# A change to a kernel

A Trainium2 kernel in raw Bass. Each change is traced through the code before it is run; then its result is given, and at the end why.

## The inputs

From the reference program:

~~~python
kernel_name = 'mk_seq_postln_d2_jaxref_r8_af3cf1'
~~~

The reference program's inputs, by name, type and shape:

~~~text
L0_attn_hidden_states: float32 [2, 1024, 128]
L0_attn_in_proj_w: float32 [512, 128]
L0_attn_conv_w: float32 [256, 4]
L0_attn_conv_b: float32 [256]
L0_attn_out_proj_w: float32 [128, 256]
L0_attn_log_dt: float32 [256]
L0_attn_A_re: float32 [256, 16]
L0_attn_A_im: float32 [256, 16]
L0_attn_C_re: float32 [256, 16]
L0_attn_C_im: float32 [256, 16]
L0_attn_D_skip: float32 [256]
L0_ffn_router_w: float32 [128, 64]
L0_ffn_router_b: float32 [64]
L0_ffn_w1: float32 [64, 128, 32]
L0_ffn_b1: float32 [64, 32]
L0_ffn_w2: float32 [64, 32, 128]
L0_ffn_b2: float32 [64, 128]
L0_ffn_sw1: float32 [2, 128, 256]
L0_ffn_sb1: float32 [2, 256]
L0_ffn_sw2: float32 [2, 256, 128]
L0_ffn_sb2: float32 [2, 128]
L1_attn_norm1_w: float32 [128]
L1_attn_norm2_w: float32 [128]
L1_attn_g_wq: float32 [128, 128]
L1_attn_g_kv_down: float32 [128, 32]
L1_attn_g_k_up: float32 [32, 32]
L1_attn_g_v_up: float32 [32, 32]
L1_attn_g_wo: float32 [128, 128]
L1_attn_l_wq: float32 [128, 128]
L1_attn_l_wk: float32 [128, 32]
L1_attn_l_wv: float32 [128, 32]
L1_attn_l_wo: float32 [128, 128]
L1_ffn_Wr: float32 [128, 8]
L1_ffn_br: float32 [8]
L1_ffn_W1: float32 [8, 128, 512]
L1_ffn_W2: float32 [8, 512, 128]
~~~

## The kernel

This version passes the check below. Parts that the changes do not touch are left out, as marked.

~~~python
import numpy as np
from contextlib import ExitStack
import concourse.bass as bass
from concourse import mybir
B, L, DM = 2, 1024, 128
T = B * L
CH = 512
NCH = T // CH
DIN, NST = 256, 16
MH = DIN // 128
Q = 32
NJ = L // Q
GC = 8
NG = MH * 32 // GC
E1, H1, ES, HS1 = 64, 32, 2, 256
KB1 = E1 * H1 // 128
KBS = ES * HS1 // 128
E2, FF2 = 8, 512
H, KVH, HD, LAT, WIN = 16, 4, 8, 32, 32
QL = 128 - WIN
NL = -(-L // QL)
LP = WIN + NL * QL
NQT = L // 128
NT = T // 128
AREA = 33000
EPS_LN, EPS_RMS = 1e-5, 1e-6
MAGIC = 12582912.0
TWO_PI = 6.283185
C1, C2 = 6.28125, 0.0019350051879882812
C3 = 2 * np.pi - C1 - C2
LOG_EXP = "natural_log_exp_and_others"
LOG2E, LN2H, LN2L = 1.4426950408889634, 0.693359375, -2.12194440e-4
K_Q31, K_MRE, K_MIM, K_LROW, K_JROW, K_SEL = 0, 1, 2, 3, 36, 68
K_MEAN, K_HEAD, K_DEN, K_ID, K_CAUS, K_BAND, K_N = 72, 200, 328, 456, 584, 712, 808
def constants():
# ... lines 36 to 66 left out
    first = np.tile(np.arange(E2, 0, -1, dtype=np.float32), (128, NT))
# ... lines 68 to 72 left out
def lay_out(x):
# ... lines 74 to 115 left out
    a["r2_b"] = np.tile(x["L1_ffn_br"], (128, 1))
# ... lines 117 to 119 left out
    return {k: np.ascontiguousarray(v) for k, v in a.items()}
def spread(ap, axis, n):
    dims = [list(d) for d in ap.ap]
    return bass.AP(tensor=ap.tensor, offset=ap.offset, ap=dims[:axis] + [[0, n]] + dims[axis:])
def build(nc, dram, out, stages=99):
    f32, f32r, bf16, i32 = (mybir.dt.float32, mybir.dt.float32r, mybir.dt.bfloat16, mybir.dt.int32)
    ALU, ACT, AX = mybir.AluOpType, mybir.ActivationFunctionType, mybir.AxisListType
    ADD, SUB, MUL = ALU.add, ALU.subtract, ALU.mult
    stack = ExitStack()
    def sem(name):
        return stack.enter_context(nc.semaphore(name))
    def sb(name, shape, dt=f32):
        return stack.enter_context(nc.sbuf_tensor(name, shape, dt))
    with stack:
        cst = sb("cst", [128, K_N])
        X = sb("X", [128, T])
# ... lines 136 to 141 left out
        two = [stack.enter_context(nc.psum_tensor(f"banks{i}", [128, 2, CH], f32)) for i in range(4)]
        bank = [two[i // 2][:, i % 2, :] for i in range(8)]
# ... lines 144 to 146 left out
        with nc.sbuf_tensor("arena", [128, AREA], f32) as arena:
            pass
        def place(at, *shape, dt=f32):
            n = int(np.prod(shape))
            words = n // (2 if dt == bf16 else 1)
            assert at + words <= AREA, (at, shape)
            v = arena[:, at:at + words]
            if dt != f32:
                v = v.bitcast(dt)
            names = "abcd"[:len(shape)]
            return v.rearrange(f"p ({' '.join(names)}) -> p {' '.join(names)}",
                               **{k: s for k, s in zip(names, shape)})
        def place_half(at, *shape):
            names = "abcd"[:len(shape)]
            n = int(np.prod(shape))
            assert at + n <= AREA and at % 8 == 0, (at, shape)
            with ExitStack() as here:
                if at:
                    here.enter_context(nc.sbuf_tensor(f"below_{len(halves)}", [128, at], f32))
                v = here.enter_context(nc.sbuf_tensor(f"half_{len(halves)}", [128, n], f32r))
                halves.append(v)
            return v[:, :].rearrange(f"p ({' '.join(names)}) -> p {' '.join(names)}",
                                     **{k: s for k, s in zip(names, shape)})
        halves = []
        def halve(eng, high, low, value, done):
            link(eng, eng.tensor_copy(high, value))
            eng.tensor_tensor(low, value, high.bitcast(f32), SUB).then_inc(done, 1)
        def product(pe, o, w, x, start, stop):
            (wh, wl), (xh, xl) = w, x
            pe.matmul(o, wh, xh, start=start, stop=False)
            pe.matmul(o, wh, xl, start=False, stop=False)
            return pe.matmul(o, wl, xh, start=False, stop=stop)
        def const(at, n, rows=128):
            return cst[0:rows, at:at + n]
        chain = {}
        def link(eng, ins):
            s = chain[eng.engine]
            s[1] += 1
            ins.then_inc(s[0], 1)
            eng.wait_ge(s[0], s[1])
# ... lines 187 to 197 left out
        def tok(c):
            return slice(c * CH, (c + 1) * CH)
        def xn_tok(c):
            return xn[:, c // 2, WIN + c % 2 * CH:WIN + (c % 2 + 1) * CH]
        def pe_norm(pe, k, rms):
            if not rms:
                for c in range(NCH):
                    pe.wait_ge(resid_ready, NCH * resid_index[k] + c + 1)
                    pe.matmul(bank[c][:, :], const(K_MEAN, 128), X[:, tok(c)], start=True, stop=True)\
                        .then_inc(mean_ready, 1)
            for c in range(NCH):
                pe.wait_ge(square_ready, NCH * k + c + 1)
                pe.matmul(bank[4 + c][:, :], const(K_MEAN, 128), sq[:, tok(c)], start=True, stop=True)\
                    .then_inc(var_ready, 1)
        def act_norm(act, k, rms):
# ... lines 213 to 223 left out
            for c in range(NCH):
                act.wait_ge(var_ready, NCH * k + c + 1)
                link(act, act.activation(y0[:, tok(c)], bank[4 + c][:, :], ACT.Ln,
                                         bias=eps[:, rms:rms + 1]))
                act.activation(y0[:, tok(c)], y0[:, tok(c)], ACT.Exp, scale=-0.5).then_inc(guess_ready, 1)
        def rsqrt_step(dve, guess, square, tmp, eps_value):
            link(dve, dve.scalar_tensor_tensor(tmp, guess, -0.5, guess, MUL, MUL))
            link(dve, dve.scalar_tensor_tensor(tmp, square, eps_value, tmp, ADD, MUL))
            link(dve, dve.scalar_tensor_tensor(guess, tmp, 1.5, guess, ADD, MUL))
        def dve_norm(dve, k, rms):
            if not rms:
                for c in range(NCH):
                    dve.wait_ge(mean_ready, ln_index[k] * NCH + c + 1)
                    dve.tensor_tensor(dev[:, tok(c)], X[:, tok(c)], bank[c][:, :], SUB).then_inc(dev_ready, 1)
            for c in range(NCH):
                dve.wait_ge(guess_ready, NCH * k + c + 1)
# ... lines 240 to 258 left out
        EU = place(at, 64, 32); at += 2048
        EV = place(at, 64, 32); at += 2048
        F1 = place(at, 64, Q + 1); at += 64 * (Q + 1)
        F2 = place(at, 64, Q + 1); at += 64 * (Q + 1)
        TP = place(at, 64, Q); at += 2048
# ... lines 264 to 278 left out
        kd = nc.dram_tensor("taps", (4, 64, 64), f32, kind="Internal").ap()
# ... lines 280 to 317 left out
            def to_states(k):
                m, c0 = k // 4, GC * (k % 4)
                pe.wait_ge(xq_ready, m + 1)
                if k >= 2:
                    pe.wait_ge(uv_used, k - 1)
                for w, b0 in ((EU, 0), (EV, 2)):
                    for c in range(GC):
                        for g in range(4):
                            r = slice(32 * g, 32 * g + 32)
                            ins = pe.matmul(bank[b0 + k % 2][r, 64 * c:64 * c + 64], w[r, 32 * m + c0 + c, :],
                                            xq[r, m, :, c0 + c], start=True, stop=True)
                ins.then_inc(uv_ready, 1)
# ... lines 330 to 363 left out
        def lookup(act, n, dst, src, func, **kw):
            act.wait_ge(tables, n)
            act.activation(dst, src, func, **kw).then_inc(looked_up, 1)
        def act_ssm(act):
            for n in range(2 * MH * NCH):
                m, c = n // NCH, n % NCH
                act.wait_ge(xz_ready, n + 1)
                if m < MH:
                    d = xpad[:, m, c // 2, 3 + c % 2 * CH:3 + (c % 2 + 1) * CH]
                    if n == 0:
                        act.wait_ge(tables, 4)
                    act.activation(d, bank[n % 4][:, :], ACT.Copy).then_inc(xz_out, 1)
                else:
                    act.activation(sz[:, m - MH, tok(c)], bank[n % 4][:, :], ACT.Silu).then_inc(xz_out, 1)
# ... lines 378 to 399 left out
        def to_turns(dve, f, w, k):
            link(dve, dve.tensor_scalar(k, w, 1 / (2 * np.pi), MAGIC, MUL, ADD))
            link(dve, dve.tensor_scalar(k, k, MAGIC, None, SUB))
            for part in (C1, C2, C3):
                link(dve, dve.scalar_tensor_tensor(w, k, -part, w, MUL, ADD))
            return dve.tensor_scalar(f, w, 1 / (2 * np.pi), None, MUL)
        def wrap(dve, v, k):
            link(dve, dve.tensor_scalar(k, v, MAGIC, MAGIC, ADD, SUB))
            link(dve, dve.tensor_tensor(v, v, k, SUB))
        def dve_tables(dve):
# ... lines 410 to 436 left out
            link(dve, dve.tensor_scalar(k1, v1, MAGIC, MAGIC, ADD, SUB))
            dve.tensor_tensor(v1, v1, k1, SUB).then_inc(tables, 1)
            dve.memset(xpad[:, :, :, 0:3], 0.0).then_inc(tables, 1)
            dve.wait_ge(tables, 4)
# ... lines 441 to 449 left out
            def cmul(re, im, ar, ai, br, bi, conj):
                link(dve, dve.tensor_tensor(t1, ar, br, MUL))
                link(dve, dve.tensor_tensor(t2, ai, bi, MUL))
                link(dve, dve.tensor_tensor(re, t1, t2, ADD if conj else SUB))
                link(dve, dve.tensor_tensor(t1, ai, br, MUL))
                link(dve, dve.tensor_tensor(t2, ar, bi, MUL))
                link(dve, dve.tensor_tensor(im, t1, t2, SUB if conj else ADD))
# ... lines 457 to 474 left out
            lrow = spread(const(K_LROW, Q + 1), 1, 64)
            dve.tensor_tensor(m2, spread(A2, 2, Q + 1), lrow, MUL).then_inc(tables, 1)
            link(dve, dve.tensor_tensor(v2, spread(FR2, 2, Q + 1), lrow, MUL))
            link(dve, dve.tensor_scalar(s2, v2, MAGIC, MAGIC, ADD, SUB))
            dve.tensor_tensor(v2, v2, s2, SUB).then_inc(tables, 1)
            jrow = spread(const(K_JROW, NJ), 1, 64)
            link(dve, dve.tensor_tensor(sin_j, spread(FR2, 2, NJ), jrow, MUL))
            link(dve, dve.tensor_scalar(cos_j, sin_j, MAGIC, MAGIC, ADD, SUB))
            dve.tensor_tensor(sin_j, sin_j, cos_j, SUB).then_inc(tables, 1)
            dve.wait_ge(looked_up, 8)
            link(dve, dve.scalar_tensor_tensor(h2, h2, -2.0, h2, MUL, MUL))
# ... lines 486 to 502 left out
        def act_tables(act):
            a1, f1, v1 = (w[:, 0:1024].rearrange("p (c n) -> p c n", n=NST) for w in tmpw[:3])
            mag1, s1, h1 = (w[:, 1024:2048].rearrange("p (c n) -> p c n", n=NST) for w in tmpw[:3])
            lookup(act, 1, SN2, FR2, ACT.Sin, scale=TWO_PI)
            lookup(act, 1, SH2, FR2, ACT.Sin, scale=TWO_PI / 2)
            lookup(act, 3, s1, v1, ACT.Sin, scale=TWO_PI)
            lookup(act, 3, h1, v1, ACT.Sin, scale=TWO_PI / 2)
            lookup(act, 3, mag1, a1, ACT.Exp, scale=q31)
        def act_tables2(act):
            v2, m2, s2, h2 = (w.rearrange("p (c l) -> p c l", l=Q + 1) for w in tmpw)
            lookup(act, 6, m2, m2, ACT.Exp)
            lookup(act, 6, s2, v2, ACT.Sin, scale=TWO_PI)
            lookup(act, 6, h2, v2, ACT.Sin, scale=TWO_PI / 2)
            act.wait_ge(tables, 7)
            act.activation(cos_j, sin_j, ACT.Sin, scale=TWO_PI / 2).then_inc(looked_up, 1)
            act.wait_ge(looked_up, 9)
            act.activation(sin_j, sin_j, ACT.Sin, scale=TWO_PI).then_inc(looked_up, 1)
        def dve_ssm(dve):
            dve.wait_ge(taps_out, 16)
# ... lines 522 to 567 left out
        def act_ssm2(act):
            for n in range(MH * B):
                m, b = n // B, n % B
                act.wait_ge(conv_done, n + 1)
                o = u[:, m, L * b:L * b + L]
                act.activation(o, o, ACT.Silu, bias=ssm_col[:, 6 * m + 4:6 * m + 5]).then_inc(u_ready, 1)
            for k in range(NG):
                m, c0 = k // 4, GC * (k % 4)
                act.wait_ge(y_ready, k + 1)
                act.activation(ysb[:, m, :, c0:c0 + GC],
                               bank[4 + k % 2][:, :].rearrange("p (c t) -> p t c", c=GC), ACT.Copy).then_inc(y_copied, 1)
# ... lines 579 to 604 left out
        before = [sum(kb < KB1 for c, kb in steps1[:n]) for n in range(len(steps1) + 1)]
# ... lines 606 to 617 left out
        def sp_moe1(sp):
            names = [n for n in wts]
            for n in names:
                sp.dma_start(wts[n][:, :], dram[n]).then_inc(m1_in, 16)
            sp.wait_ge(y_ready, NG)
            sp.dma_start(m1_w2, dram["m1_w2"].rearrange("p (a b) -> p a b", b=128)).then_inc(late_in, 16)
            sp.dma_start(sel1_f, dram["sel1"].rearrange("p (a b) -> p a b", b=128)).then_inc(late_in, 16)
# ... lines 625 to 632 left out
            def turn(g):
                if g == 0:
                    pe.wait_ge(cw_ready, 1)
                if g >= 2:
                    pe.wait_ge(cwt_split, g - 1)
                for t in range(4 * g, 4 * g + 4):
                    ins = pe.transpose(bank[3 + g % 2][:, 128 * (t % 4):128 * (t % 4) + 128],
                                       cw2[:, t].rearrange("p a e -> p (a e)"), const(K_ID, 128))
                ins.then_inc(cwt_ready, 1)
# ... lines 642 to 698 left out
        def low_half(eng, n):
            kb = steps1[n][1]
            if kb < KB1:
                eng.wait_ge(high_done, before[n] + 1)
            else:
                eng.wait_ge(silu_done, n + 1)
            if n >= 3:
                eng.wait_ge(down_done, n - 2)
            high, low = h_halves[n % 3]
            eng.tensor_tensor(low, (hidw if kb < KB1 else hid)[n % 3], high.bitcast(f32), SUB)\
                .then_inc(split_done, 1)
        def act_moe1(act):
            act.wait_ge(soft_in, 2)
            act.activation(logits, logits, ACT.Exp).then_inc(soft_out, 1)
            for n in range(len(steps1) + 1):
                if n < len(steps1):
# ... lines 715 to 727 left out
                    ins.then_inc(silu_done, 1)
                if n >= 1 and steps1[n - 1][1] < KB1:
                    m = n - 1
                    act.wait_ge(scaled, before[m] + 1)
# ... lines 732 to 734 left out
        def dve_moe1(dve):
            dve.wait_ge(m1_in, 16 * len(wts))
            for h in range(2):
                dve.wait_ge(route_ready, h + 1)
                ins = dve.tensor_tensor(logits[:, 8 * h:8 * h + 8], bank[h][:, :].rearrange("p (t e) -> p t e", e=E1),
                                        spread(wts["r1_b"][:, :], 1, 8), ADD)
                if h == 0:
                    link(dve, ins)
            ins.then_inc(soft_in, 1)
            dve.wait_ge(soft_in, 1)
            link(dve, dve.tensor_reduce(rowv[:, 0], logits, AX.X, ALU.max))
            dve.tensor_tensor(logits, logits, spread(rowv[:, 0], 2, E1), SUB).then_inc(soft_in, 1)
            link(dve, dve.memset(cwt[64:96, :], 1.0))
            dve.wait_ge(soft_out, 1)
# ... lines 749 to 753 left out
            link(dve, ins)
            link(dve, dve.tensor_tensor(kept, logits, kept, SUB))
            link(dve, dve.tensor_reduce(rowv[:, 1], kept, AX.X, ADD))
            link(dve, dve.reciprocal(rowv[:, 2], rowv[:, 1]))
            link(dve, dve.tensor_tensor(cw2[:, :, 0], kept, spread(rowv[:, 2], 2, E1), MUL))
            dve.tensor_copy(cw2[:, :, 1], cw2[:, :, 0]).then_inc(cw_ready, 1)
            for g in range(NCH):
# ... lines 761 to 763 left out
                link(dve, dve.tensor_copy(o, w[:, :]))
                dve.tensor_tensor(o[64:128], w[64:128, :], o[64:128].bitcast(f32), SUB).then_inc(cwt_split, 1)
            def result(c):
                dve.wait_ge(m1_out, c + 1)
                dve.tensor_tensor(X[:, tok(c)], X[:, tok(c)], bank[6 + c % 2][:, :], ADD).then_inc(resid_ready, 1)
            N = len(steps1)
            for n in range(N + 5):
                if n < N and steps1[n][1] < KB1:
                    dve.wait_ge(silu_done, n + 1)
                    dve.wait_ge(spread_ready, before[n] + 1)
# ... lines 774 to 779 left out
                if n - 5 in last_of:
                    result(last_of.index(n - 5))
        q9 = [place(8448 * b, H, NL * QL, dt=bf16) for b in range(B)]
        k9 = [place(16896 + 2176 * b, KVH, LP, dt=bf16) for b in range(B)]
        vt = place(21248, B * NL, KVH, 32)
        rope = place(24064, 2, L + CH)
        parts = [place(27136 + 768 * n, 3, CH, dt=bf16) for n in range(3)]
        rot = [work[:, CH * n:CH * n + CH] for n in range(5)]
        rot2, rtm = work[:, CH * 5:CH * 6], work[:, CH * 6:CH * 7]
        rsq = [work[:, CH * n:CH * n + CH] for n in (7, 8)]
        rgs = [work[:, CH * n:CH * n + CH] for n in (9, 10)]
        lat = work[0:LAT, CH * 12:CH * 16]
        RING = 6
        probs = [work[:, 2 * CH * n:2 * CH * n + 2 * CH] for n in range(RING)]
        osb = [work[:, CH * n:CH * n + CH] for n in (12, 13)]
        onrm = [work[:, CH * n:CH * n + CH] for n in (14, 15)]
        rec, rec2 = place(29440, CH), place(27136, CH)
        q_dram = [nc.dram_tensor(f"q_parts{n}", (3, 128, T), bf16, kind="Internal").ap() for n in range(2)]
        k_dram = [nc.dram_tensor(f"k_parts{n}", (3, 32, T), bf16, kind="Internal").ap() for n in range(2)]
        lat_ready, lat_copied, v_ready, v_copied = (sem(n) for n in ("lat_ready", "lat_copied", "v_ready", "v_copied"))
        rope_in, pr_ready, rot_ready, rsq_ready, ms_ready, gs_ready, parts_ready = (
            sem(n) for n in ("rope_in", "pr_ready", "rot_ready", "rsq_ready", "ms_ready", "gs_ready", "parts_ready"))
        parts_out = [sem(f"parts_out{n}") for n in range(3)]
        in9 = [sem(f"relayout_in{b}") for b in range(B)]
        pads = sem("pads")
        normed9, high_ready, rest_ready, mid_ready = (
            sem(n) for n in ("item_normed", "high_ready", "rest_ready", "mid_ready"))
        x_in = place(30000, T)
        x_kept, x_added = sem("x_kept"), sem("x_added")
        def pool_attn(pool):
            pool.wait_ge(x_split, NCH)
            pool.wait_ge(normed, 2 * NCH)
            for b in range(B):
                link(pool, pool.memset(arena[64:128, 8448 * b:8448 * b + 8448], 0.0))
                link(pool, pool.memset(arena[64:128, 16896 + 2176 * b:16896 + 2176 * b + 2176], 0.0))
                pool.memset(k9[b][0:64, :, 0:WIN], 0.0)
                pool.memset(k9[b][0:64, :, WIN + L:LP], 0.0)
                pool.memset(q9[b][0:64, :, L:NL * QL], 0.0).then_inc(pads, 1)
                pool.wait_ge(pads, b + 1)
            for c in range(NCH):
                pool.tensor_copy(x_in[:, tok(c)], X[:, tok(c)]).then_inc(x_kept, 1)
            pool_parts(pool, 0)
            for c in range(NCH):
                pool.wait_ge(x_kept, c + 1)
                pool.wait_ge(normed, NCH * 3 + c + 1)
                pool.tensor_tensor(X[:, tok(c)], X[:, tok(c)], x_in[:, tok(c)], ADD).then_inc(x_added, 1)
            pool_parts(pool, 1)
        def pool_parts(pool, n):
            for i in range(NIT + 1):
                if i < NIT:
                    j = NIT * n + i
                    pool.wait_ge(high_ready, j + 1)
                    pool.tensor_tensor(rot[i], rot[i], parts[slot_of[j]][:, 0], SUB).then_inc(rest_ready, 1)
                if i >= 1:
                    j = NIT * n + i - 1
                    pool.wait_ge(mid_ready, j + 1)
                    pool.tensor_tensor(parts[slot_of[j]][:, 2], rot[i - 1], parts[slot_of[j]][:, 1], SUB)\
                        .then_inc(parts_ready, 1)
        scores_ready, exp_done, masked, pv_done, guessed = (
            sem(n) for n in ("scores_ready", "exp_done", "masked", "pv_done", "den_guessed"))
        osb_ready, den_ready, on_ready, wo_ready, added = (
            sem(n) for n in ("osb_ready", "den_ready", "on_ready", "wo_ready", "added"))
        NIT = 1 + NCH
        sends = [KVH if i == 0 else 1 for i in range(NIT)] * 2
        slot_of = [j % 3 for j in range(2 * NIT)]
        def sent(j):
            return 16 * sum(sends[m] for m in range(j + 1) if slot_of[m] == slot_of[j])
        def item_banks(i):
            return [(4, 5), (2, 3), (0, 1), (2, 3), (0, 1)][i]
        def sp_attn(sp, n):
            if n == 0:
                sp.wait_ge(normed, 2 * NCH)
            else:
                sp.wait_ge(parts_ready, NIT)
            sp.dma_start(rope, dram["rope"][n]).then_inc(rope_in, 16)
            for i in range(NIT):
# ... lines 856 to 865 left out
                if i in (2, 4):
# ... lines 867 to 869 left out
                    sp.wait_ge(pads, b + 1)
                    if n == 1 and b == 0:
                        sp.wait_ge(pv_done, UG)
                    for a in range(3):
                        for c in range(3):
# ... lines 875 to 879 left out
        def v_tiles(n):
            return [(b, i) for b in range(B) for i in range(NL if n else NQT)]
        def pe_proj(pe, n):
            kv, q = (wts["g_kv"], wts["g_q"]) if n == 0 else (wts["l_kv"], wts["l_q"])
# ... lines 884 to 892 left out
            for t, (b, i) in enumerate(v_tiles(n)):
                l = lat[:, (NQT * b + i) * 128:(NQT * b + i) * 128 + 128] if n == 0 else xn[:, b, QL * i:QL * i + 128]
                ins = pe.matmul(bank[t // 16][:, 32 * (t % 16):32 * (t % 16) + 32], l, kv[:, 64:96],
                                start=True, stop=True)
# ... lines 897 to 913 left out
            def mean_square(i):
                j = NIT * n + i
                pe.wait_ge(rsq_ready, j + 1)
                if i >= 2:
                    pe.wait_ge(normed9, j - 1)
                pe.matmul(bank[6 + i % 2][:, :], const(K_HEAD, 128), rsq[i % 2], start=True, stop=True)\
                    .then_inc(ms_ready, 1)
# ... lines 921 to 927 left out
        def act_proj(act, n):
# ... lines 929 to 932 left out
            def squares(i):
                j = NIT * n + i
                act.wait_ge(rot_ready, j + 1)
                if i >= 2:
                    act.wait_ge(ms_ready, j - 1)
                act.activation(rsq[i % 2], rot[i], ACT.Square).then_inc(rsq_ready, 1)
            def part(i, m):
                j = NIT * n + i
                act.wait_ge((normed9, rest_ready)[m], j + 1)
                if m == 0 and j >= 3:
                    act.wait_ge(parts_out[slot_of[j]], sent(j - 3))
                act.activation(parts[slot_of[j]][:, m], rot[i], ACT.Copy).then_inc((high_ready, mid_ready)[m], 1)
            squares(0)
            squares(1)
            for i in range(NIT + 2):
                if i < NIT:
# ... lines 949 to 952 left out
                    link(act, act.activation(rgs[i % 2], bank[6 + i % 2][:, :], ACT.Ln, bias=eps[:, 1:2]))
                    act.activation(rgs[i % 2], rgs[i % 2], ACT.Exp, scale=-0.5).then_inc(gs_ready, 1)
                if i + 2 < NIT:
                    squares(i + 2)
# ... lines 957 to 960 left out
        def dve_proj(dve, n):
            if n == 1:
                dve.wait_ge(pv_done, UG)
            link(dve, dve.memset(vt, 1.0))
            if n == 1:
# ... lines 966 to 975 left out
            def rotate(i):
                j = NIT * n + i
                b0, b1 = item_banks(i)
                at = L if i == 0 else (i - 1) % 2 * CH
                dve.wait_ge(pr_ready, j + 1)
                if n:
                    dve.wait_ge(parts_ready, NIT)
                r = rot[i]
                link(dve, dve.tensor_tensor(r, bank[b0][:, :], rope[:, 0, at:at + CH], MUL))
                link(dve, dve.tensor_tensor(rot2, bank[b1][:, :], rope[:, 1, at:at + CH], MUL))
                dve.tensor_tensor(r, r, rot2, ADD).then_inc(rot_ready, 1)
            def finish(i):
                j = NIT * n + i
                r = rot[i]
                dve.wait_ge(gs_ready, j + 1)
                rsqrt_step(dve, rgs[i % 2], bank[6 + i % 2][:, :], rtm, EPS_RMS)
                dve.tensor_tensor(r, r, rgs[i % 2], MUL).then_inc(normed9, 1)
# ... lines 993 to 998 left out
        def tiles(n):
            if n == 0:
                return [(b, t, t + 1) for b in range(B) for t in range(NQT)]
            return [(b, t, 1) for b in range(B) for t in range(NL)]
        def units(n):
            return [(o, kt) for o, (b, t, nk) in enumerate(tiles(n)) for kt in range(nk)]
        UG, UL = len(units(0)), len(units(1))
        width = (128, QL)
        base_u, base_o = (0, UG), (0, len(tiles(0)))
        def ends(n):
            return {u: o for u, (o, kt) in enumerate(units(n)) if kt == tiles(n)[o][2] - 1}
        D_COPY, D_DEN, D_GUESS, D_NORM, D_OUT = 2, 3, 4, (3, 4), (6, 6)
        def wo_group(n, o):
            b, t, _ = tiles(n)[o]
            per = 4 if n == 0 else 5
            w = width[n]
            count = NQT if n == 0 else NL
            first = t // per * per
            full = t % per == per - 1 or t == count - 1
            g = sum(1 for m in range(o) if wo_full(n, m))
            return (t % per) * w, full, (L * b + first * w, min(L * b + (t + 1) * w, L * b + L)), g
        def wo_full(n, o):
            b, t, _ = tiles(n)[o]
            per = 4 if n == 0 else 5
            return t % per == per - 1 or t == (NQT if n == 0 else NL) - 1
        def pe_core(pe, n):
            U, E, TL, w = units(n), ends(n), tiles(n), width[n]
            wo = wts["g_o" if n == 0 else "l_o"]
            def scores(u, hp):
                o, kt = U[u]
                b, t, _ = TL[o]
                if hp == 0 and kt == 0 and t == 0:
                    pe.wait_ge(in9[b], 18 * 16 * (n + 1))
                if u == 0:
                    pe.wait_ge(parts_ready, NIT * (n + 1))
                else:
                    pe.wait_ge(exp_done, 2 * (base_u[n] + u) + hp - 1)
                k0 = WIN + 128 * kt if n == 0 else QL * t
                for kv in (2 * hp, 2 * hp + 1):
                    out_ = bank[kv][:, 0:4 * w].rearrange("p (h q) -> p h q", h=4)
                    ins = pe.matmul(out_, k9[b][:, kv, k0:k0 + 128],
                                    q9[b][:, 4 * kv:4 * kv + 4, w * t:w * t + w], start=True, stop=True)
                ins.then_inc(scores_ready, 1)
            def values(u):
                o, kt = U[u]
                b, t, nk = TL[o]
                if kt == nk - 1:
                    pe.wait_ge(masked, 2 * (base_o[n] + o + 1))
                else:
                    pe.wait_ge(exp_done, 2 * (base_u[n] + u + 1))
                if kt == 0 and o >= 2:
                    pe.wait_ge(osb_ready, base_o[n] + o - 1)
                tile = (NQT if n == 0 else NL) * b + (kt if n == 0 else t)
                for kv in range(KVH):
                    p = probs[(2 * u + kv // 2) % RING]
                    ins = pe.matmul(bank[4 + o % 2][32 * kv:32 * kv + 32, 0:4 * w], vt[:, tile, kv, :],
                                    p[:, kv % 2 * CH:kv % 2 * CH + 4 * w], start=(kt == 0), stop=(kt == nk - 1))
                ins.then_inc(pv_done, 1)
            def denominators(o):
                pe.wait_ge(osb_ready, base_o[n] + o + 1)
                if o >= 1:
                    pe.wait_ge(on_ready, base_o[n] + o)
                pe.matmul(bank[6][:, 0:4 * w], const(K_DEN, 128), osb[o % 2][:, 0:4 * w], start=True, stop=True)\
                    .then_inc(den_ready, 1)
            def outputs(o):
                at, full, cols, g = wo_group(n, o)
                pe.wait_ge(on_ready, base_o[n] + o + 1)
                if at == 0 and g >= 1:
                    if n == 0:
                        pe.wait_ge(resid_ready, NCH * 2 + g)
                    elif (g - 1) % 3 == 0:
                        pe.wait_ge(added, (g - 1) // 3 + 1)
                    else:
                        pe.wait_ge(resid_ready, NCH * 3 + (g - 1) // 3 * 2 + (g - 1) % 3)
                for h in range(4):
                    ins = pe.matmul(bank[7][:, at:at + w], wo[:, 128 * h:128 * h + 128],
                                    onrm[o % 2][:, w * h:w * h + w], start=(h == 0), stop=(h == 3))
                ins.then_inc(wo_ready, 1)
            scores(0, 0)
            scores(0, 1)
            for u in range(len(U) + D_OUT[n]):
                if u + 1 < len(U):
                    scores(u + 1, 0)
                if 1 <= u <= len(U):
                    values(u - 1)
                if u + 1 < len(U):
                    scores(u + 1, 1)
                if u - D_OUT[n] in E:
                    outputs(E[u - D_OUT[n]])
                if u - D_DEN in E:
                    denominators(E[u - D_DEN])
        def act_core(act, n):
            U, E, w = units(n), ends(n), width[n]
            for u in range(len(U) + D_GUESS):
                for hp in range(2 if u < len(U) else 0):
                    s = 2 * u + hp
                    act.wait_ge(scores_ready, 2 * base_u[n] + s + 1)
                    if s >= RING:
                        act.wait_ge(pv_done, base_u[n] + (s - RING) // 2 + 1)
                    p = probs[s % RING].rearrange("p (k c) -> p k c", k=2)[:, :, 0:4 * w]
                    act.activation(p, two[hp][:, :, 0:4 * w], ACT.Exp, scale=HD ** -0.5).then_inc(exp_done, 1)
                if n == 1 and u - D_GUESS in E:
                    o = E[u - D_GUESS]
                    act.wait_ge(den_ready, base_o[n] + o + 1)
                    if o >= 1:
                        act.wait_ge(on_ready, base_o[n] + o)
                    link(act, act.activation(rec[:, 0:4 * w], bank[6][:, 0:4 * w], ACT.Ln))
                    act.activation(rec[:, 0:4 * w], rec[:, 0:4 * w], ACT.Exp, scale=-1.0).then_inc(guessed, 1)
                if u - D_COPY in E:
                    o = E[u - D_COPY]
                    act.wait_ge(pv_done, base_u[n] + u - D_COPY + 1)
                    if o >= 2:
                        act.wait_ge(on_ready, base_o[n] + o - 1)
                    act.activation(osb[o % 2][:, 0:4 * w], bank[4 + o % 2][:, 0:4 * w], ACT.Copy)\
                        .then_inc(osb_ready, 1)
        def dve_core(dve, n):
            U, E, TL, w = units(n), ends(n), tiles(n), width[n]
            if n == 1:
                dve.wait_ge(parts_out[0], sent(max(j for j in range(2 * NIT) if slot_of[j] == 0)))
            mask = spread(spread(const(K_CAUS, 128) if n == 0 else const(K_BAND, QL), 1, 4), 1, 2)
            for u in range(len(U) + D_OUT[n]):
                if u < len(U) and u in E:
                    for hp in range(2):
                        s = 2 * u + hp
                        dve.wait_ge(exp_done, 2 * base_u[n] + s + 1)
                        v = probs[s % RING].rearrange("p (k c) -> p k c", k=2)[:, :, 0:4 * w]\
                            .rearrange("p k (h q) -> p k h q", h=4)
                        dve.tensor_tensor(v, v, mask, MUL).then_inc(masked, 1)
                if u - D_NORM[n] in E:
                    o = E[u - D_NORM[n]]
                    d, r, r2 = bank[6][:, 0:4 * w], rec[:, 0:4 * w], rec2[:, 0:4 * w]
                    if n == 0:
                        dve.wait_ge(den_ready, base_o[n] + o + 1)
                        link(dve, dve.reciprocal(r, d))
                    else:
                        dve.wait_ge(guessed, o + 1)
                        link(dve, dve.tensor_tensor(r2, d, r, MUL))
                        link(dve, dve.scalar_tensor_tensor(r2, r2, 2.0, r, SUB, MUL))
                    if o >= 2:
                        dve.wait_ge(wo_ready, base_o[n] + o - 1)
                    dve.scalar_tensor_tensor(onrm[o % 2][:, 0:4 * w], osb[o % 2][:, 0:4 * w],
                                             1.0 if n == 0 else -1.0, r if n == 0 else r2, MUL, MUL)\
                        .then_inc(on_ready, 1)
                if u - D_OUT[n] in E:
                    o = E[u - D_OUT[n]]
                    at, full, (x0, x1), g = wo_group(n, o)
                    if full:
                        dve.wait_ge(wo_ready, base_o[n] + o + 1)
                        dve.wait_ge(x_kept if n == 0 else x_added, NCH)
                        ins = dve.tensor_tensor(X[:, x0:x1], X[:, x0:x1], bank[7][:, 0:x1 - x0], ADD)
                        ins.then_inc(resid_ready if n == 0 or g % 3 > 0 else added, 1)
        r2w, r2b, firstw, sel2f = wts["r2_w"], wts["r2_b"], wts["first"], wts["sel2"]
        m2_w1 = place(0, E2 * FF2)
        m2_w2 = place(E2 * FF2, E2 * 4, 128)
        D0 = 16896
        rt = place(D0, NT, E2)
        mk = place(D0 + 128, NT, E2)
        mk2 = place(D0 + 256, NT, 2 * E2)
# ... lines 1157 to 1160 left out
        pbx = place(D0 + 4864, T)
        ge = [work[:, 3 * T + CH * n:3 * T + CH * n + CH] for n in range(4)]
        up_halves = [place_half(D, E2 * FF2) for D in (2 * E2 * FF2, 0)]
        down_halves = [place_half(D, E2 * 4, 128) for D in (3 * E2 * FF2, E2 * FF2)]
        x2_halves = [[place_half(D0 + 6912 + CH * (2 * n + a), CH) for a in range(2)] for n in range(2)]
        xe = [[place_half(D0 + 8960 + CH * (2 * n + a), CH) for a in range(2)] for n in range(2)]
        g_halves = [[place_half(D0 + 11008 + CH * (2 * n + a), CH) for a in range(2)] for n in range(4)]
        w2_split, x2_split, gelu_split = (sem(n) for n in ("w_split_2", "x_split_2", "gelu_split"))
        route2_ready, sig_in, sig_out, mk_ready, mt_ready, mt_copied = (
# ... lines 1170 to 1172 left out
        KBE = FF2 // 128
        XFIRST = 5
        def sp_moe2(sp):
            sp.wait_ge(pv_done, UG + NL)
            sp.dma_start(m2_w1, dram["m2_w1"]).then_inc(m2_in, 16)
            sp.dma_start(m2_w2, dram["m2_w2"].rearrange("p (a b) -> p a b", b=128)).then_inc(m2_in, 16)
        def pe_moe2(pe):
# ... lines 1180 to 1185 left out
            for g in range(NCH):
                if g >= 2:
                    pe.wait_ge(mt_copied, g - 1)
                for t in range(4 * g, 4 * g + 4):
                    ins = pe.transpose(bank[1 + g % 2][0:16, 128 * (t % 4):128 * (t % 4) + 128], mk2[:, t], const(K_ID, 128))
                ins.then_inc(mt_ready, 1)
            pe.wait_ge(mt_copied, NCH)
# ... lines 1193 to 1199 left out
            def masks(n):
                c, e = n // E2, n % E2
                if n >= 1:
                    pe.wait_ge(xe_ready, n)
                pe.matmul(bank[0][:, :], selb[0:16, e, :], mtb[0:16, tok(c)], start=True, stop=True)\
                    .then_inc(mb_ready, 1)
            def up(m):
                n, k = m // KBE, m % KBE
                e = n % E2
                pe.wait_ge(xe_ready, n + 1)
                if m >= 4:
                    pe.wait_ge(gelu_done, m - 3)
                pe.wait_ge(w2_split, 2 * e + 1)
                at = FF2 * e + 128 * k
                product(pe, bank[1 + m % 4][:, :], [w[:, at:at + 128] for w in up_halves], xe[n % 2],
                        True, True).then_inc(up2_ready, 1)
            def down(m):
                n, k = m // KBE, m % KBE
                c, e = n // E2, n % E2
                if e == 0 and k == 0 and c >= 2:
                    pe.wait_ge(resid_ready, NCH * 4 + c - 1)
                pe.wait_ge(gelu_split, m + 1)
                pe.wait_ge(w2_split, 2 * e + 2)
                product(pe, bank[6 + c % 2][:, :], [w[:, KBE * e + k, :] for w in down_halves], g_halves[m % 4],
                        e == 0 and k == 0, e == E2 - 1 and k == KBE - 1).then_inc(down2, 1)
            masks(0)
            masks(1)
            M = NCH * E2 * KBE
# ... lines 1228 to 1235 left out
        def act_moe2(act):
            act.wait_ge(sig_in, 1)
            act.activation(rt, rt, ACT.Sigmoid).then_inc(sig_out, 1)
            for m in range(NCH * E2 * KBE):
                act.wait_ge(up2_ready, m + 1)
                if m >= 4:
                    act.wait_ge(down2, m - 3)
                act.activation(g_halves[m % 4][0], bank[1 + m % 4][:, :], ACT.Gelu)
                act.activation(ge[m % 4], bank[1 + m % 4][:, :], ACT.Gelu).then_inc(gelu_done, 1)
        def pool_moe2(pool):
            pool.wait_ge(m2_in, 32)
            pool.wait_ge(pv_done, UG + UL)
            def chunk(c):
                pool.wait_ge(normed, NCH * 4 + c + 1)
                if c >= 2:
                    pool.wait_ge(xe_ready, E2 * (c - 1))
                halve(pool, x2_halves[c % 2][0], x2_halves[c % 2][1], X[:, tok(c)], x2_split)
# ... lines 1253 to 1261 left out
        def dve_moe2(dve):
# ... lines 1263 to 1272 left out
            link(dve, dve.tensor_tensor(mk2[:, :, 0:E2], mk, spread(mrow[:, 1], 2, E2), ALU.is_equal))
            dve.tensor_tensor(mk2[:, :, E2:], mk2[:, :, 0:E2], spread(mrow[:, 0], 2, E2), MUL).then_inc(mk_ready, 1)
            for c in range(NCH):
                dve.wait_ge(mt_ready, c + 1)
# ... lines 1277 to 1281 left out
            def result(c):
                dve.wait_ge(m2_out_at(c)[0], m2_out_at(c)[1])
                t = pbx[:, tok(c)]
                link(dve, dve.tensor_tensor(t, t, bank[6 + c % 2][:, :], MUL))
                dve.tensor_tensor(X[:, tok(c)], X[:, tok(c)], t, ADD).then_inc(resid_ready, 1)
            def masked_tokens(n):
                c = n // E2
                dve.wait_ge(mb_ready, n + 1)
                dve.wait_ge(x2_split, c + 1)
                if n >= 2:
                    dve.wait_ge(up2_ready, KBE * (n - 1))
                for a in range(2):
                    ins = dve.tensor_tensor(xe[n % 2][a], x2_halves[c % 2][a].bitcast(f32), bank[0][:, :], MUL)
                ins.then_inc(xe_ready, 1)
            masked_tokens(0)
            masked_tokens(1)
            for m in range(NCH * E2 * KBE):
# ... lines 1299 to 1301 left out
                high, low = g_halves[m % 4]
                dve.tensor_tensor(low, ge[m % 4], high.bitcast(f32), SUB).then_inc(gelu_split, 1)
                n = m // KBE + 2
                if m % KBE == 1 and n < NCH * E2:
# ... lines 1306 to 1309 left out
        def m2_out_at(c):
            return down2, KBE * E2 * (c + 1)
# ... lines 1312 to 1332 left out
        def _(pool):
            if stages >= 2:
                pool_moe1(pool)
            if stages >= 3:
                pool_attn(pool)
            if stages >= 4:
                pool_moe2(pool)
# ... lines 1340 to 1391 left out
def kernel(**inputs):
    from concourse import bacc
    from concourse.bass_utils import run_bass_kernel_spmd
    nc = bacc.Bacc("TRN2", target_bir_lowering=False, num_devices=1)
    arrays = {"in_" + k: v for k, v in lay_out({k: np.asarray(v) for k, v in inputs.items()}).items()}
    dram = {k[3:]: nc.dram_tensor(k, v.shape, mybir.dt.from_np(v.dtype), kind="ExternalInput").ap()
            for k, v in arrays.items()}
    out = nc.dram_tensor("out", (DM, T), mybir.dt.float32, kind="ExternalOutput").ap()
    build(nc, dram, out)
    r = run_bass_kernel_spmd(nc, [arrays], core_ids=[0])
    return np.ascontiguousarray(np.asarray(r.results[0]["out"]).T).reshape(B, L, DM)
~~~

## The check

Each version is built for the chip and then run in the instruction-level simulator with its race detector on. The run must end, and the outputs must be finite and agree with the reference within bounds. A version can fail by a data race, a semaphore race, a deadlock, NaN or inf, wrong values, a read of memory that it has not written, or a refusal by the build. The simulator fills memory that was never written with NaN and refuses most reads of bytes that still belong to an earlier tile. The race detector takes semaphore waits and drains, with what follows from them, as order. Queue order serves between TensorE's matmuls and transposes, except in the row-tile case below; on another engine it does not order a compute instruction's write after an earlier compute instruction's read, whatever the distance. It also counts as data races, when nothing orders them, two engines on one PSUM bank and 32-partition quadrant, reads included; two matmuls from different row tiles of one tiling mode into one bank and quadrant; and two Pool instructions in which different Q7 cores both read or both write the same 16 partitions, the cores being counted from each operand's start partition. A wait on an engine's compute instruction covers its earlier compute instructions. Most reads of SBUF or PSUM bytes last written under another tensor's name are refused, padding included.

## Change 1, to the kernel above

~~~diff
--- before.py
+++ after.py
@@ -793,7 +793,7 @@
         probs = [work[:, 2 * CH * n:2 * CH * n + 2 * CH] for n in range(RING)]
         osb = [work[:, CH * n:CH * n + CH] for n in (12, 13)]
         onrm = [work[:, CH * n:CH * n + CH] for n in (14, 15)]
-        rec, rec2 = place(29440, CH), place(27136, CH)
+        rec, rec2 = [place(29440, CH), place(27136 + CH, CH)], place(27136, CH)
         q_dram = [nc.dram_tensor(f"q_parts{n}", (3, 128, T), bf16, kind="Internal").ap() for n in range(2)]
         k_dram = [nc.dram_tensor(f"k_parts{n}", (3, 32, T), bf16, kind="Internal").ap() for n in range(2)]
         lat_ready, lat_copied, v_ready, v_copied = (sem(n) for n in ("lat_ready", "lat_copied", "v_ready", "v_copied"))
@@ -824,6 +824,7 @@
                 pool.wait_ge(normed, NCH * 3 + c + 1)
                 pool.tensor_tensor(X[:, tok(c)], X[:, tok(c)], x_in[:, tok(c)], ADD).then_inc(x_added, 1)
             pool_parts(pool, 1)
+            pool_core(pool)
         def pool_parts(pool, n):
             for i in range(NIT + 1):
                 if i < NIT:
@@ -837,6 +838,7 @@
                         .then_inc(parts_ready, 1)
         scores_ready, exp_done, masked, pv_done, guessed = (
             sem(n) for n in ("scores_ready", "exp_done", "masked", "pv_done", "den_guessed"))
+        masked_by_pool, den_read = sem("masked_by_pool"), sem("den_read")
         osb_ready, den_ready, on_ready, wo_ready, added = (
             sem(n) for n in ("osb_ready", "den_ready", "on_ready", "wo_ready", "added"))
         NIT = 1 + NCH
@@ -1043,7 +1045,11 @@
                 o, kt = U[u]
                 b, t, nk = TL[o]
                 if kt == nk - 1:
-                    pe.wait_ge(masked, 2 * (base_o[n] + o + 1))
+                    if n == 0:
+                        pe.wait_ge(masked, 2 * (o + 1))
+                    else:
+                        pe.wait_ge(masked, 2 * base_o[n] + o + 1)
+                        pe.wait_ge(masked_by_pool, o + 1)
                 else:
                     pe.wait_ge(exp_done, 2 * (base_u[n] + u + 1))
                 if kt == 0 and o >= 2:
@@ -1057,7 +1063,7 @@
             def denominators(o):
                 pe.wait_ge(osb_ready, base_o[n] + o + 1)
                 if o >= 1:
-                    pe.wait_ge(on_ready, base_o[n] + o)
+                    pe.wait_ge(den_read, base_o[n] + o)
                 pe.matmul(bank[6][:, 0:4 * w], const(K_DEN, 128), osb[o % 2][:, 0:4 * w], start=True, stop=True)\
                     .then_inc(den_ready, 1)
             def outputs(o):
@@ -1090,6 +1096,14 @@
         def act_core(act, n):
             U, E, w = units(n), ends(n), width[n]
             for u in range(len(U) + D_GUESS):
+                if n == 1 and u - D_GUESS in E:
+                    o = E[u - D_GUESS]
+                    r = rec[o % 2][:, 0:4 * w]
+                    act.wait_ge(den_ready, base_o[n] + o + 1)
+                    if o >= 2:
+                        act.wait_ge(on_ready, base_o[n] + o - 1)
+                    link(act, act.activation(r, bank[6][:, 0:4 * w], ACT.Ln))
+                    act.activation(r, r, ACT.Exp, scale=-1.0).then_inc(guessed, 1)
                 for hp in range(2 if u < len(U) else 0):
                     s = 2 * u + hp
                     act.wait_ge(scores_ready, 2 * base_u[n] + s + 1)
@@ -1097,13 +1111,6 @@
                         act.wait_ge(pv_done, base_u[n] + (s - RING) // 2 + 1)
                     p = probs[s % RING].rearrange("p (k c) -> p k c", k=2)[:, :, 0:4 * w]
                     act.activation(p, two[hp][:, :, 0:4 * w], ACT.Exp, scale=HD ** -0.5).then_inc(exp_done, 1)
-                if n == 1 and u - D_GUESS in E:
-                    o = E[u - D_GUESS]
-                    act.wait_ge(den_ready, base_o[n] + o + 1)
-                    if o >= 1:
-                        act.wait_ge(on_ready, base_o[n] + o)
-                    link(act, act.activation(rec[:, 0:4 * w], bank[6][:, 0:4 * w], ACT.Ln))
-                    act.activation(rec[:, 0:4 * w], rec[:, 0:4 * w], ACT.Exp, scale=-1.0).then_inc(guessed, 1)
                 if u - D_COPY in E:
                     o = E[u - D_COPY]
                     act.wait_ge(pv_done, base_u[n] + u - D_COPY + 1)
@@ -1111,34 +1118,47 @@
                         act.wait_ge(on_ready, base_o[n] + o - 1)
                     act.activation(osb[o % 2][:, 0:4 * w], bank[4 + o % 2][:, 0:4 * w], ACT.Copy)\
                         .then_inc(osb_ready, 1)
+        def core_mask(n):
+            return spread(spread(const(K_CAUS, 128) if n == 0 else const(K_BAND, QL), 1, 4), 1, 2)
+        def masked_part(s, w):
+            return probs[s % RING].rearrange("p (k c) -> p k c", k=2)[:, :, 0:4 * w]\
+                .rearrange("p k (h q) -> p k h q", h=4)
+        def pool_core(pool):
+            for u in range(UL):
+                pool.wait_ge(exp_done, 2 * (UG + u) + 2)
+                v = masked_part(2 * u + 1, width[1])
+                pool.tensor_tensor(v, v, core_mask(1), MUL).then_inc(masked_by_pool, 1)
         def dve_core(dve, n):
             U, E, TL, w = units(n), ends(n), tiles(n), width[n]
             if n == 1:
                 dve.wait_ge(parts_out[0], sent(max(j for j in range(2 * NIT) if slot_of[j] == 0)))
-            mask = spread(spread(const(K_CAUS, 128) if n == 0 else const(K_BAND, QL), 1, 4), 1, 2)
+            mask, r2 = core_mask(n), rec2[:, 0:4 * w]
+            def weigh(o, sign, r):
+                if o >= 2:
+                    dve.wait_ge(wo_ready, base_o[n] + o - 1)
+                dve.scalar_tensor_tensor(onrm[o % 2][:, 0:4 * w], osb[o % 2][:, 0:4 * w], sign, r, MUL, MUL)\
+                    .then_inc(on_ready, 1)
             for u in range(len(U) + D_OUT[n]):
+                if n == 1 and u - D_NORM[n] in E:
+                    o = E[u - D_NORM[n]]
+                    r = rec[o % 2][:, 0:4 * w]
+                    dve.wait_ge(guessed, o + 1)
+                    dve.tensor_tensor(r2, bank[6][:, 0:4 * w], r, MUL).then_inc(den_read, 1)
+                    dve.wait_ge(den_read, base_o[n] + o + 1)
+                    link(dve, dve.scalar_tensor_tensor(r2, r2, 2.0, r, SUB, MUL))
+                    weigh(o, -1.0, r2)
                 if u < len(U) and u in E:
-                    for hp in range(2):
-                        s = 2 * u + hp
-                        dve.wait_ge(exp_done, 2 * base_u[n] + s + 1)
-                        v = probs[s % RING].rearrange("p (k c) -> p k c", k=2)[:, :, 0:4 * w]\
-                            .rearrange("p k (h q) -> p k h q", h=4)
+                    s = 2 * u
+                    for hp in range(2 if n == 0 else 1):
+                        dve.wait_ge(exp_done, 2 * base_u[n] + s + hp + 1)
+                        v = masked_part(s + hp, w)
                         dve.tensor_tensor(v, v, mask, MUL).then_inc(masked, 1)
-                if u - D_NORM[n] in E:
+                if n == 0 and u - D_NORM[n] in E:
                     o = E[u - D_NORM[n]]
-                    d, r, r2 = bank[6][:, 0:4 * w], rec[:, 0:4 * w], rec2[:, 0:4 * w]
-                    if n == 0:
-                        dve.wait_ge(den_ready, base_o[n] + o + 1)
-                        link(dve, dve.reciprocal(r, d))
-                    else:
-                        dve.wait_ge(guessed, o + 1)
-                        link(dve, dve.tensor_tensor(r2, d, r, MUL))
-                        link(dve, dve.scalar_tensor_tensor(r2, r2, 2.0, r, SUB, MUL))
-                    if o >= 2:
-                        dve.wait_ge(wo_ready, base_o[n] + o - 1)
-                    dve.scalar_tensor_tensor(onrm[o % 2][:, 0:4 * w], osb[o % 2][:, 0:4 * w],
-                                             1.0 if n == 0 else -1.0, r if n == 0 else r2, MUL, MUL)\
-                        .then_inc(on_ready, 1)
+                    dve.wait_ge(den_ready, base_o[n] + o + 1)
+                    dve.reciprocal(r2, bank[6][:, 0:4 * w]).then_inc(den_read, 1)
+                    dve.wait_ge(den_read, base_o[n] + o + 1)
+                    weigh(o, 1.0, r2)
                 if u - D_OUT[n] in E:
                     o = E[u - D_OUT[n]]
                     at, full, (x0, x1), g = wo_group(n, o)
~~~

### Trace

1. The hunks in order.
 - `rec` becomes two buffers, arena words 29440..29951 and 27648..28159. `rec2` stays at 27136..27647.
 - `pool_attn` now ends with `pool_core`.
 - Two semaphores are new, `masked_by_pool` and `den_read`.
 - `values` for n=1 waits `masked >= 2*base_o+o+1` and `masked_by_pool >= o+1`.
 - `denominators` waits `den_read` instead of `on_ready`.
 - In `act_core` the guess moves ahead of the exponentials, alternates `rec`, and waits `on_ready` for o-2.
 - `pool_core` masks slots 2u+1 for n=1.
 - `dve_core` puts the n=1 norm before the mask and masks one half only. For n=0 the reciprocal goes into `rec2`, with `den_read` raised on it.

2. Sizes: QL=96, NL=11, NQT=8, UG=72, UL=22, `base_o=(0,16)`. `parts[n]` holds 3*512 bf16, which is 768 words. So parts[0] is 27136..27903, parts[1] is 27904..28671 and parts[2] is 28672..29439. `rec2` lies in parts[0]. The new `rec[1]` lies across parts[0] and parts[1]. Every place is below 33000.

3. Mask counts. The n=0 pass raises `masked` 32 times. For n=1, o=0 the wait is 33, met by the first even-half mask; o=21 waits 54, the last. `masked_by_pool` runs 1..22. DVE takes slot 2u%6 and Pool slot (2u+1)%6. Pool waits `exp_done` 2(UG+u)+2, which covers that half. ACT refills a slot only after `pv_done`, and `values` has waited on both masks. Pool's operands are all in SBUF and start at partition 0, so each core keeps its own partitions. These counts agree.

4. Can ACT write `rec[1]` while a send still reads parts[0] in the second attention? Slot 0 is last used by j=9. `dve_core(1)` opens with `dve.wait_ge(parts_out[0], sent(...))`. ACT first writes `rec[1]` at o=1 after `den_ready` 18. PE's `denominators(1)` waits `den_read` 17, raised by DVE after that wait, so the chain orders it. Slot 1 is last used by j=7 (item 2), whose data the b=0 relayout needs. The wait for its send falls in left-out lines of `sp_attn`; nothing printed speaks against it.

5. Deadlock from the moved guess? At ACT trip u (n=1) it needs `den_ready` for o=u-4, issued by PE in trip u-1. That needs `osb_ready` from ACT trip u-2 and `den_read` for u-5 from DVE trip u-1. The latter needs `guessed` from ACT trip u-1. PE's `scores(u, 1)` needs exponentials of trip u-1 only. `weigh(u-5)` needs outputs(u-7), issued by PE in trip u-1 ahead of the denominators. No cycle appears. In the last trips, u=22..25, no exponentials remain and the same chain holds.

6. Bank 6. PE overwrites it for o after `den_read` of o-1. That increment sits on DVE's read, and ACT's Ln read precedes `guessed`, for which DVE waited. For n=0 only DVE reads it. This is closed by `pe.wait_ge(den_read, base_o[n] + o)`.

7. `rec` reuse. ACT at o>=2 waits `on_ready` for o-2, whose `weigh` comes after both reads of `rec[o % 2]`. Closed.

8. `rec2` reuse at n=0. `weigh(o, 1.0, r2)` reads `r2`, and the next `dve.reciprocal(r2, ...)` writes it. What orders the write after that read? DVE queue order does not count for a write after a read. The ends are u=0, 2, 5, ..., and the norms run at u=3 (o=0) and u=5 (o=1).
 - After `weigh(0)`, trip 4 holds nothing for DVE (u=4 is not an end). Trip 5 masks u=5 after `exp_done` 11 and 12, then waits `den_ready` 2.
 - `exp_done` 12 (s=11) rests on `scores_ready` and `pv_done` 3. `values(2)` behind that rests on `masked` 4, raised by DVE in trip 2, before `weigh(0)`.
 - `den_ready` 2 rests on `osb_ready` 2 and `den_read` 1. `den_read` 1 is raised by `reciprocal(0)`, which precedes `weigh(0)`.
 - PE's `outputs(0)`, the waiter on `on_ready` 1, is in PE trip 6, while `denominators(1)` is in trip 5. ACT's first `on_ready` wait is the copy of o=2 in trip 7.

 No wait therefore covers `weigh(0)` before `reciprocal(1)` writes 27136..27647. The removed `on_ready` wait in `denominators` supplied that order.

9. The same question for n=1. At o=5 the guess is in ACT trip 9. ACT trip 8 copied o'=6 after waiting `on_ready` 16+5, which covers `weigh(4)`, so DVE's wait on `guessed` covers it. At o=21 (trip 25) ACT trip 24 has no copy, since 22 is not a tile, and the guess waits only `on_ready` 36, up to index 19. `weigh(20)` is uncovered there as well, a second instance.

10. `rec2` against the sends at n=0. Formerly n=0 used words 29440 up, clear of `parts`. Now `reciprocal(0)` writes parts[0], whose slot at n=0 carries j=0 and j=3. PE's first scores wait `parts_ready` 5 and `in9[0]` 288. The b=0 relayout is issued under i==2, before item 3's send on SP. `parts_ready` shows that Pool wrote the part, not that DMA has read it. The `parts_out[0]` wait in `dve_core` is under `n == 1`. ACT's wait for slot 0 at j=3 asks only for `sent(0)`. Among printed lines nothing holds DVE until the j=3 send has been read. Lines of `sp_attn` and `dve_proj` are left out, but the i=3 send follows the in9[0] relayout in the loop.

11. Weighing. Step 8 is the firmest: DVE's write of `rec2` at the second tile is not ordered after DVE's own read of it, on every schedule. Step 10 is a further conflict on the same words with a DMA read, met at the first tile and possibly reported earlier. Both are data races; counts and slots elsewhere agree, and no deadlock is expected. The forecast is a data race on `rec2` in the first attention.

Verdict before the run: it fails with a data race (chance of passing: 4 in 100).

### Result

The version failed with a data race.

~~~text
RaceCondition: Single-core race (core 0)
WRITE(arena) without proper synchronization with prior op READ(arena) that updates parts_out0 to 80, but this WRITE only waited on parts_out0 >= 64. The prior op is SDMA packets on HWDGE queue of SP (qSPDynamicHW) engines 0,1,2,3,4,5,6,7,8,9,10,11,12,13,14,15 (#84 on engine 0).
Prior Instruction I-148 :  SP DMACopy wait:S[parts_ready]>=4 out=[dt.bfloat16@q_parts0_set+1024:[[2048, 128], [262144, 3], [1, 512]]] in=[dt.bfloat16@arena_set+54272:[[66000, 128], [512, 3], [1, 512]]] queue=qSPDynamicHW mode=Copy oob_is_err=True cce_op=AluOpType.bypass single_packet=False ant_dge_precooked=True  update:S[parts_out0]+=16
Current Instruction I-9391 : DVE Reciprocal wait:S[den_ready]>=1 out=[dt.float32@arena_set+27136:[[33000, 128], [1, 512]]] in=[dt.float32@banks3_set:[[1024, 128], [1, 512]]]  update:S[den_read]++1
~~~

## Trying a fix

Step 10 found it: I-148, the j=3 send, reads parts[0] at bf16 offset 54272, word 27136, where I-9391 reciprocal(0) writes rec2; sent(3)=80, only sent(0)=64 waited. Use rec[0] for n=0. Steps 8 and 9 also need an on_ready wait on DVE.

~~~diff
--- before.py
+++ after.py
@@ -1144,4 +1144,6 @@
                     r = rec[o % 2][:, 0:4 * w]
                     dve.wait_ge(guessed, o + 1)
+                    if o >= 1:
+                        dve.wait_ge(on_ready, base_o[n] + o)
                     dve.tensor_tensor(r2, bank[6][:, 0:4 * w], r, MUL).then_inc(den_read, 1)
                     dve.wait_ge(den_read, base_o[n] + o + 1)
@@ -1157,7 +1159,10 @@
                     o = E[u - D_NORM[n]]
                     dve.wait_ge(den_ready, base_o[n] + o + 1)
-                    dve.reciprocal(r2, bank[6][:, 0:4 * w]).then_inc(den_read, 1)
+                    if o >= 1:
+                        dve.wait_ge(on_ready, base_o[n] + o)
+                    r = rec[0][:, 0:4 * w]
+                    dve.reciprocal(r, bank[6][:, 0:4 * w]).then_inc(den_read, 1)
                     dve.wait_ge(den_read, base_o[n] + o + 1)
-                    weigh(o, 1.0, r2)
+                    weigh(o, 1.0, r)
                 if u - D_OUT[n] in E:
                     o = E[u - D_OUT[n]]
~~~

The first attention writes only 29440..29951, clear of parts and x_in, as before the change. Each on_ready wait asks for o-1's weigh, already queued on DVE, so it adds no cycle and orders both buffers' reuse. The den_read release of bank 6 stays. What remains is rec[1] over parts[1]: the wait for the j=7 send is likely in left-out relayout lines. A pass is expected. Chance of passing: 88 in 100.

The patched version passed the check.

The run confirms the patched version under the race detector; it was not run on a chip. The patch cures the reported overlap and orders the rewrites of steps 8 and 9, though the `on_ready` hunk was not tested alone. It gives up `rec2` at n=0. The pass shows that the writes of `rec[1]` are ordered after the j=7 send; which left-out line waits for that send is not printed.

## Why change 1 failed

The deciding rule comes from the race message: an engine's write over bytes that a DMA reads must be ordered after that read, here by way of that DMA's completion increment, with the writer's own wait or through other waits. The Trainium skill's DMA page agrees that only the full count says a transfer is done. Before the change, the n=0 reciprocal stayed just past `parts[2]`. A chip has the same unordered overwrite and could send reciprocals into `q_parts0`; whether timing would expose it was not run.

The trace in hindsight. The forecast of a data race on `rec2` in the first attention was right. Step 10 decided it: it names the j=3 send, `sent(0)` and the missing n=0 wait. Step 11 ranks step 8 first, and the reported pair is step 10's, as its "possibly reported earlier" allowed.

Steps 8 and 9 recount correctly (norms at trips 3 and 5, `outputs(0)` at 6; `on_ready` 36 reaches index 19), but neither pair was reported, so the runs confirm neither. The patched version has neither: `dve.wait_ge(on_ready, base_o[n] + o)` precedes each rewrite. Step 10 leaned partly on left-out `sp_attn` lines, and the message settles that doubt. Step 4's slot 1 send also rested on left-out lines; the patched version keeps `rec[1]` and passed.

To carry over. When a change moves a scratch result into words that an outgoing DMA reads, check in every pass that the write is ordered after every earlier send's read of those words, for example by a wait for its full completion count, the writer's own or through other engines' waits. A wait under `n == 1` does not protect n == 0.
